# A change to a kernel

A Trainium2 kernel in Tile. Each change is traced through the code before it is run; then its result is given, and at the end why.

## The inputs

From the reference program:

~~~python
kernel_name = 'mk_perceiver_d2_seqx_r4_b8f390'
~~~

The reference program's inputs, by name, type and shape:

~~~text
x: float32 [16, 64, 256]
ctx_1024: float32 [16, 1601, 256]
mask_BxS_ik1: int32 [16, 64]
L0_xattn_Wq: float32 [256, 256]
L0_xattn_bq: float32 [256]
L0_xattn_Wk: float32 [256, 256]
L0_xattn_bk: float32 [256]
L0_xattn_Wv: float32 [256, 256]
L0_xattn_bv: float32 [256]
L0_xattn_Wfc: float32 [256, 256]
L0_xattn_bfc: float32 [256]
L0_attn_W_DQ: float32 [128, 16]
L0_attn_W_UQ: float32 [16, 128]
L0_attn_W_DKV: float32 [256, 16]
L0_attn_W_UKV: float32 [32, 256]
L0_attn_W_QR: float32 [64, 16]
L0_attn_W_KR: float32 [64, 16]
L0_attn_W_O: float32 [16, 16]
L0_attn_q_norm_w: float32 [16]
L0_attn_k_norm_w: float32 [16]
L0_ffn_tile_sigs: float32 [8, 32]
L0_ffn_W: float32 [8, 256, 256]
L0_ffn_b: float32 [8, 256]
L1_xattn_Wq: float32 [256, 256]
L1_xattn_bq: float32 [256]
L1_xattn_Wk: float32 [256, 256]
L1_xattn_bk: float32 [256]
L1_xattn_Wv: float32 [256, 256]
L1_xattn_bv: float32 [256]
L1_attn_W_in: float32 [2056, 256]
L1_attn_conv_w: float32 [512, 1, 4]
L1_attn_conv_b: float32 [512]
L1_attn_A_log: float32 [8, 64]
L1_attn_D: float32 [8]
L1_attn_dt_bias: float32 [8]
L1_attn_W_out: float32 [256, 512]
L1_ffn_gate_w: float32 [64, 256]
L1_ffn_gate_bias: float32 [64]
L1_ffn_We_gate: float32 [64, 256, 128]
L1_ffn_We_up: float32 [64, 256, 128]
L1_ffn_We_down: float32 [64, 128, 256]
L1_ffn_Ws_gate: float32 [256, 128]
L1_ffn_Ws_up: float32 [256, 128]
L1_ffn_Ws_down: float32 [128, 256]
~~~

## The kernel

This version passes the check below. Parts that the changes do not touch are left out, as marked.

~~~python
import math
from contextlib import ExitStack
import numpy as np
import concourse.bass as bass
import concourse.tile as tile
from concourse import mybir
from concourse._compat import with_exitstack
F32 = mybir.dt.float32
I32 = mybir.dt.int32
U32 = mybir.dt.uint32
AF = mybir.ActivationFunctionType
ALU = mybir.AluOpType
AX = mybir.AxisListType
PSUM = bass.MemoryType.PSUM
P = 128
B, S, D = 16, 64, 256
NTOK = B * S
NG = NTOK // P
SK = 1601
KC = 12
KMAIN = KC * P
KREM = SK - KMAIN
H, HD = 16, 16
NT_FFN = 8
NL = 6
NH, DS = 8, 64
DI = 512
E, F, TOPK = 64, 128, 8
CAP = 192
NBLK = 6
NQUAD = E // 4
QROWS = NBLK * P
NSLOT = NQUAD * QROWS
NOSLOT = 1 << 14
DX = D + 2 * TOPK
NAHEAD, NPE = 5, 4
BIG = 3.0e38
EPS_RMS = 1.1920929e-07
_COLS = {}
def _layout(parts):
    at = 0
    for name, width in parts:
        _COLS[name] = (at, width)
        at += width
    return at
NCONST = _layout(
# ... lines 47 to 70 left out
    def put(name, a):
        at, width = _COLS[name]
        c[: a.shape[0], at : at + width] = a.reshape(a.shape[0], width)
# ... lines 74 to 113 left out
def _bc(ap, axis, n):
    v = ap.unsqueeze(axis)
    shape = list(v.shape)
    shape[axis] = n
    return v.to_broadcast(shape)
@with_exitstack
def perceiver_kernel(ctx: ExitStack, tc: tile.TileContext, a: dict, consts: bass.AP, out: bass.AP):
    nc = tc.nc
    V, A, G, T = nc.vector, nc.scalar, nc.gpsimd, nc.tensor
    cst = ctx.enter_context(tc.tile_pool(name="cst", bufs=1))
    small = ctx.enter_context(tc.tile_pool(name="small", bufs=4))
    ct = cst.tile([P, NCONST1], F32, name="ct")
    nc.sync.dma_start(out=ct, in_=consts[:, 0:NCONST1])
    def const(name, rows=P):
        at, width = _COLS[name]
        return ct[:rows, at : at + width]
    def const2(name):
        at, width = _COLS[name]
        return ct2[:, at - NCONST2 : at - NCONST2 + width]
    ident = const("ident")
    dram = ctx.enter_context(tc.tile_pool(name="dram", bufs=1, space=bass.MemoryType.DRAM))
    xbuf = dram.tile([NSLOT, DX], F32, name="xbuf")
    ybuf = dram.tile([NTOK * TOPK, D], F32, name="ybuf")
    x = cst.tile([P, NG, D], F32, name="x")
    nc.scalar.dma_start(out=x, in_=a["x"].rearrange("b s d -> (b s) d").rearrange("(g p) d -> p g d", p=P))
    neghalf = cst.tile([P, 32], F32, name="neghalf")
    G.memset(neghalf, -0.5)
    ones = cst.tile([1, P], F32, name="ones")
    G.memset(ones, 1.0)
    zero = cst.tile([P, DX // 2], F32, name="zero")
# ... lines 144 to 146 left out
    def clear(lo, hi):
        nc.sync.dma_start(out=xbuf0[:, 2 * lo : 2 * hi, :], in_=_bc(zero, 1, 2 * (hi - lo)))
        lo, hi = (n * NTOK * TOPK // NSLOT for n in (lo, hi))
        nc.sync.dma_start(out=ybuf0[:, 2 * lo : 2 * hi, :], in_=_bc(zero[:, 0 : D // 2], 1, 2 * (hi - lo)))
    flip = [0]
    def evac(dst, src):
        flip[0] ^= 1
        if flip[0]:
            V.tensor_copy(dst, src)
        else:
            A.copy(dst, src)
    def layernorm(src, name, xn, parted=False):
        st = small.tile([P, 6], F32, tag="ln_st", name=f"st_{name}")
        V.bn_stats(st, src)
        mv = small.tile([P, 2], F32, tag="ln_mv", name=f"mv_{name}")
        V.bn_aggr(mv, st)
        ve = small.tile([P, 1], F32, tag="ln_ve", name=f"ve_{name}")
        V.tensor_scalar(ve, mv[:, 1:2], 1e-5, None, ALU.add)
        rs = small.tile([P, 1], F32, tag="ln_rs", name=f"rs_{name}")
        G.tensor_tensor(rs, ve, neghalf[:, 0:1], ALU.pow)
        if parted:
            src, to = src.rearrange("p (k c) -> p k c", c=2), xn.rearrange("p (c k) -> p k c", c=2)
        else:
            to = xn
        V.tensor_scalar(to, src, mv[:, 0:1], rs, ALU.subtract, ALU.mult)
        return xn
    ps_b = ctx.enter_context(tc.tile_pool(name="ps_b", bufs=8, space=PSUM))
    def psb(shape, name):
        return ps_b.tile(shape, F32, tag="b", name=name)
    pst = psm = psb
    def drive(*kinds):
        now, holder = 0.0, None
        state = [{"limit": limit, "todo": list(makers), "active": []} for limit, makers in kinds]
        while True:
            for k in state:
                while k["todo"] and sum(not c["tail"] for c in k["active"]) < k["limit"]:
                    k["active"].append({"gen": k["todo"].pop(0)(), "at": now, "want": False, "tail": False, "of": k["active"]})
            active = [c for k in state for c in k["active"]]
            if not active:
                return
            free = [c for c in active if not c["want"] or holder in (None, id(c))]
            c = next((c for c in free if c["at"] <= now), None) or min(free, key=lambda c: c["at"])
            now = max(now, c["at"])
            if c["want"]:
                holder, c["want"] = id(c), False
# ... lines 192 to 196 left out
            now += cost
            c["at"] = now + gap
            c["want"] = sign == "want"
            c["tail"] = c["tail"] or sign == "tail"
# ... lines 201 to 203 left out
    sw = {"done": 0, "routed": 0}
    segd = dram.tile([NG * NH, (NL + 1) * P], F32, name="segd")
    def until(test):
        while not test():
            yield 0, 0.5
    def inlet(g, tile1, tile2):
        yield from until(lambda: "winT" in sw)
        xnT, winT = sw["xnT"], sw["winT"]
        tk = slice(g * P, (g + 1) * P)
        xn = layernorm(x[:, g, :], f"ss{g}", tile1([P, D], f"xn_ss{g}"))
        yield 0, 2.8
        pt = pst([P, 2, P], f"psx_ss{g}")
        for c in range(2):
            T.transpose(pt[:, c, :], xn[:, c * P : (c + 1) * P], ident)
        evac(xnT[:, :, tk], pt)
        yield 0.3, 0.6
        pm = psm([P, 4, P], f"ps_xi_{g}")
        for j in range(4):
            for c in range(2):
                T.matmul(pm[:, j, :], lhsT=winT[:, c, j, :], rhs=xnT[:, c, tk], start=c == 0, stop=c == 1)
        xp = sw["xps"][g % 2]
        A.copy(xp[:, :, :, 3 : S + 3], pm.rearrange("p j (b t) -> p j b t", b=2))
        pm = psm([P, NH], f"ps_dt_{g}")
        for c in range(2):
            T.matmul(pm, lhsT=xnT[:, c, tk], rhs=sw["wdtT"][:, c, :], start=c == 0, stop=c == 1)
        V.tensor_tensor(sw["dtr"][:, g, :], pm, sw["dtb"], ALU.add)
        xc = tile2([P, 4, 2, S], f"xc_{g}")
        for j in range(4):
            A.activation(xc[:, j, :, :], xp[:, j, :, 0:S], AF.Identity, bias=sw["cbh"][:, j : j + 1], scale=sw["cwh"][:, j, 0:1])
        for j in range(4):
            for k in range(1, 4):
                V.scalar_tensor_tensor(xc[:, j, :, :], xp[:, j, :, k : k + S], sw["cwh"][:, j, k : k + 1], xc[:, j, :, :], ALU.mult, ALU.add)
        xcf = xc.rearrange("p j b t -> p (j b t)")
        th = tile2([P, 512], f"xth_{g}")
        A.activation(th, xcf, AF.Tanh)
        V.scalar_tensor_tensor(xcf, th, 1.0, xcf, ALU.add, ALU.mult)
        yield 2.2, 5.5
        pt = pst([P, 4, P], f"ps_xt_{g}")
        for j in range(4):
            T.transpose(pt[:, j, :], xcf[:, j * P : (j + 1) * P], ident)
        evac(sw["xtok"][:, g, :], pt.rearrange("p j k -> p (j k)"))
        sw["done"] += 1
        yield 0.55, 0
    def sums(lo, hi):
        yield from until(lambda: sw["done"] >= hi)
        dv = sw["dtr"][:, lo:hi, :].rearrange("p g n -> p (g n)")
        n = (hi - lo) * NH
        def sp(name):
            return sw["pool"].tile([P, n], F32, tag=f"sp_{name}", name=f"sp_{name}_{lo}")
# ... lines 253 to 273 left out
        sg = sw["pool"].tile([n, (NL + 1) * P], F32, tag="sg", name=f"sg_{lo}")
# ... lines 275 to 281 left out
    with ExitStack() as p1:
        w1 = p1.enter_context(tc.tile_pool(name="w1", bufs=1))
        wrk = p1.enter_context(tc.tile_pool(name="wk", bufs=2))
        even = ExitStack()
        cxa = even.enter_context(tc.tile_pool(name="cxa", bufs=2, side="right"))
        setup = p1.enter_context(ExitStack())
        stg = setup.enter_context(tc.tile_pool(name="stg", bufs=4))
        cxb = []
        def tile1(shape, name):
            return wrk.tile(shape, F32, tag="k", bufs=14, name=name)
        def tile2(shape, name):
            return wrk.tile(shape, F32, tag="d", bufs=9, name=name)
        cns, cTs = {}, {}
        def load_ctx(b):
            if b >= B:
                return
            if b in (0, 1, 5, 6, 9, 12, 13):
                cn = cxa.tile([P, KC + 1, D], F32, tag="cn", name=f"cn_{b}")
            else:
                cn = cxb[0].tile([P, KC + 1, D], F32, tag="cn", bufs=3, name=f"cn_{b}")
            nc.sync.dma_start(out=cn[:, 0:KC, :], in_=a["ctx_1024"][b, 0:KMAIN, :].rearrange("(p c) d -> p c d", c=KC))
            nc.sync.dma_start(out=cn[0:KREM, KC, :], in_=a["ctx_1024"][b, KMAIN:SK, :])
            cns[b] = cn
        def turn_ctx(b):
            cn = cns[b]
            cT = (cxb[0] if b // 2 % 2 else cxa).tile([P, 2, SK], F32, tag="cT", bufs=2, name=f"cT_{b}")
            cTs[b] = cT
            for q in range(KC // 4):
                for c in range(2):
                    ps = pst([P, 4, P], f"psc_{b}_{c}_{q}")
                    for j in range(4):
                        T.transpose(ps[:, j, :], cn[:, 4 * q + j, c * P : (c + 1) * P], ident)
                    evac(cT[:, c, q * 512 : (q + 1) * 512], ps.rearrange("p j k -> p (j k)"))
                    yield 0.55, 0
            ps = pst([P, 2, KREM], f"psr_{b}")
            for c in range(2):
                T.transpose(ps[:, c, :], cn[0:KREM, KC, c * P : (c + 1) * P], ident[0:KREM, 0:KREM])
            evac(cT[:, :, KMAIN:SK], ps)
            yield 0.2, 0
        rows = stg.tile([28, P], F32, tag="rows", bufs=1, name="rows")
        at = [0]
        where = {}
        def add_rows(name, src):
            n = src.shape[0]
            nc.scalar.dma_start(out=rows[at[0] : at[0] + n, :], in_=src)
            where[name] = at[0]
            at[0] += n
        for name in ("L0_xattn_bq", "L0_xattn_bk", "L0_xattn_bv", "L1_xattn_bq", "L1_xattn_bk", "L1_attn_conv_b"):
            add_rows(name, a[name].rearrange("(r p) -> r p", p=P))
        add_rows("L1_attn_A_log", a["L1_attn_A_log"].rearrange("(r n) s -> r (n s)", n=2))
        for name in ("L0_attn_q_norm_w", "L0_attn_k_norm_w"):
            src = a[name]
            nc.scalar.dma_start(
                out=rows[at[0] : at[0] + 1, :].rearrange("r (h d) -> r h d", d=HD),
                in_=_bc(src.unsqueeze(0), 1, 8),
            )
            where[name] = at[0]
            at[0] += 1
        nrow = at[0]
        ps = pst([P, 28], "ps_rows")
        T.transpose(ps[:, 0:nrow], rows[0:nrow, :], ident[0:nrow, 0:nrow])
        cols = cst.tile([P, 28], F32, name="cols")
        V.tensor_copy(cols[:, 0:nrow], ps[:, 0:nrow])
        def col(name, j=0, n=1):
            return cols[:, where[name] + j : where[name] + j + n]
        mi = stg.tile([NG, P], I32, tag="mi", bufs=1, name="mi")
        nc.scalar.dma_start(out=mi, in_=a["mask_BxS_ik1"].rearrange("b s -> (b s)").rearrange("(g p) -> g p", p=P))
        mf = stg.tile([NG, P], F32, tag="mf", bufs=1, name="mf")
# ... lines 350 to 352 left out
        scl0 = cst.tile([P, NG], F32, name="scl0")
        V.tensor_scalar(scl0, ps, 1.0 / 16.0, None, ALU.mult)
        scl1 = cst.tile([P, NG], F32, name="scl1")
        G.memset(scl1, 1.0 / 16.0)
        def load_w(name, pool=stg, tag="wl"):
            t = pool.tile([P, 2, D], F32, tag=tag, name=f"w_{name}")
            nc.sync.dma_start(out=t, in_=a[name].rearrange("(c p) d -> p c d", p=P))
            return t
        def transposed(w, name):
            o = stg.tile([P, 2, D], F32, tag="wT", bufs=2, name=f"wT_{name}")
            for c in range(2):
                pt = pst([P, 2, P], f"pswT_{name}_{c}")
                for r in range(2):
                    T.transpose(pt[:, r, :], w[:, r, c * P : (c + 1) * P], ident)
                evac(o[:, c, :], pt.rearrange("p r k -> p (r k)"))
            return o
        def product(lhs, rhs, name):
            o = w1.tile([P, 2, D], F32, tag=f"pr_{name}", name=f"pr_{name}")
            pm = psm([P, 2, D], f"pspr_{name}")
            for c in range(2):
                for k in range(2):
                    T.matmul(pm[:, c, :], lhsT=lhs[:, k, c * P : (c + 1) * P], rhs=rhs[:, k, :], start=k == 0, stop=k == 1)
            evac(o, pm)
            return o
        def vecs(lhs, rhs_cols, name):
            o = w1.tile([P, 2], F32, tag=f"vc_{name}", name=f"vc_{name}")
            pm = psm([P, 2], f"psvc_{name}")
            for c in range(2):
                for k in range(2):
                    T.matmul(pm[:, c : c + 1], lhsT=lhs[:, k, c * P : (c + 1) * P], rhs=rhs_cols[:, k : k + 1], start=k == 0, stop=k == 1)
            V.tensor_copy(o, pm)
            return o
        def dot_all(u, v, name):
            o = w1.tile([P, 1], F32, tag=f"dt_{name}", name=f"dt_{name}")
            ub = stg.tile([P, 2, P], F32, tag="ub", bufs=1, name=f"ub_{name}")
            V.tensor_copy(ub, _bc(u, 2, P))
            pm = psm([P, 1], f"psdt_{name}")
            for k in range(2):
                T.matmul(pm, lhsT=ub[:, k, :], rhs=v[:, k : k + 1], start=k == 0, stop=k == 1)
            V.tensor_copy(o, pm)
            return o
# ... lines 394 to 397 left out
        bfc = stg.tile([1, D], F32, tag="brow", bufs=1, name="bfc")
# ... lines 399 to 405 left out
        bvb = stg.tile([P, 2, P], F32, tag="ub", bufs=1, name="bvb")
# ... lines 407 to 410 left out
        T.matmul(pm, lhsT=ones, rhs=bfc, start=False, stop=True)
        m0 = w1.tile([P, D], F32, name="m0")
        V.tensor_copy(m0, pm)
        wts = {"a": (A0, bA0, u0, s0, M0, m0)}
        def load_L1():
            wq, wk = (load_w(f"L1_xattn_{n}") for n in ("Wq", "Wk"))
            M1 = load_w("L1_xattn_Wv", w1, "L1v")
            m1 = w1.tile([P, D], F32, name="m1")
# ... lines 419 to 429 left out
            yield 2.0, 0
            wts["b"] = (A1, bA1, u1, s1, M1, m1)
        def cross(g, lay):
            Aw, bA, u, s, M, m = wts[lay]
            scl = (scl0 if lay == "a" else scl1)[:, g : g + 1]
            nm = f"{lay}_{g}"
            xs = x[:, g, :]
            xn = layernorm(xs, f"xa{nm}", tile1([P, D], f"xn_{nm}"))
# ... lines 438 to 452 left out
            cc = small.tile([P, 1], F32, tag="cc", name=f"cc_{nm}")
            V.tensor_tensor(cc, pc, s, ALU.add)
            yield 1.3, 0.2, "want"
            mx4 = small.tile([P, 4], F32, tag="mx4", name=f"mx4_{nm}")
            scs, pas = [], []
            for j in range(4):
# ... lines 459 to 469 left out
                V.reduce_max(mx4[:, j : j + 1], sc, AX.X)
                scs.append(sc)
                if j < 3:
                    yield 1.75, 0
            mx = small.tile([P, 1], F32, tag="mx", name=f"mx_{nm}")
            V.reduce_max(mx, mx4, AX.X)
            tot = small.tile([P, 1], F32, tag="tot", name=f"tot_{nm}")
            V.tensor_tensor(tot, mx, cc, ALU.add)
            off = small.tile([P, 1], F32, tag="off", name=f"off_{nm}")
            V.tensor_scalar(off, cc, tot, scl, ALU.subtract, ALU.mult)
            sm4 = small.tile([P, 4], F32, tag="sm4", name=f"sm4_{nm}")
            for j in range(4):
                n = min(512, SK - 512 * j)
                pa = tile2([P, n], f"pa_{nm}_{j}")
                A.activation(pa, scs[j], AF.Exp, bias=off, scale=scl, accum_out=sm4[:, j : j + 1])
                pas.append(pa)
            yield 0.3, 2.0, "free"
            sm = small.tile([P, 1], F32, tag="sm", name=f"sm_{nm}")
            V.reduce_sum(sm, sm4, AX.X)
            ri = small.tile([P, 1], F32, tag="ri", name=f"ri_{nm}")
# ... lines 490 to 492 left out
            def turn(j):
                n = min(512, SK - 512 * j)
                k = (n + P - 1) // P
                pt = pst([min(n, P), k, P], f"pspa_{nm}_{j}")
                for i in range(k):
                    T.transpose(pt[:, i, :], pas[j][:, i * P : min(n, (i + 1) * P)], ident)
                paT = tile2([min(n, P), k, P], f"paT_{nm}_{j}")
                evac(paT, pt)
                paTs[j] = paT
            def weigh(j, i):
                k, r = 4 * j + i, P if j < 3 else KREM
                for b in range(2):
                    T.matmul(
                        po[b * 64 : (b + 1) * 64, :],
                        lhsT=paTs[j][:, i, b * 64 : (b + 1) * 64],
                        rhs=cns[2 * g + b][0:r, k, :],
                        start=k == 0,
                        stop=k == KC,
                    )
# ... lines 512 to 519 left out
                        yield 1.05, 0
                yield 1.05, 0
                if j < 2:
                    turn(j + 2)
                    yield 0.5, 0
            weigh(3, 0)
            yield 0.5, 0.6
            o = tile1([P, D], f"o_{nm}")
            A.activation(o, po, AF.Copy, scale=ri)
            pt = pst([P, 2, P], f"poT_{nm}")
            for c in range(2):
                T.transpose(pt[:, c, :], o[:, c * P : (c + 1) * P], ident)
            oT = tile1([P, 2, P], f"oT_{nm}")
# ... lines 533 to 539 left out
        def turned(xn, name):
            ps = psb([P, 2, P], f"psx_{name}")
            for c in range(2):
                T.transpose(ps[:, c, :], xn[:, c * P : (c + 1) * P], ident)
            dst = tile1([P, 2, P], f"xnT_{name}")
            evac(dst, ps)
            return dst
        def rep(src, k, n, name):
            o = stg.tile([k, 8, n], F32, tag="rep", bufs=4, name=f"rep_{name}")
            V.tensor_copy(o, _bc(src, 1, 8))
            return o.rearrange("k h n -> k (h n)")
        def load_mla():
            bd = const("bd")
            dq = stg.tile([P, HD], F32, tag="dq", bufs=1, name="dq")
            nc.scalar.dma_start(out=dq, in_=a["L0_attn_W_DQ"])
            uq = stg.tile([HD, P], F32, tag="uq", bufs=1, name="uq")
            nc.scalar.dma_start(out=uq, in_=a["L0_attn_W_UQ"])
            dkv = stg.tile([P, 2, HD], F32, tag="dkv", bufs=1, name="dkv")
            nc.scalar.dma_start(out=dkv, in_=a["L0_attn_W_DKV"].rearrange("(c p) d -> p c d", p=P))
            ukv = stg.tile([2 * HD, 2 * P], F32, tag="ukv", bufs=1, name="ukv")
            nc.scalar.dma_start(out=ukv, in_=a["L0_attn_W_UKV"])
            qr = stg.tile([64, HD], F32, tag="qr", bufs=1, name="qr")
            nc.scalar.dma_start(out=qr, in_=a["L0_attn_W_QR"])
            kr = stg.tile([64, HD], F32, tag="kr", bufs=1, name="kr")
            nc.scalar.dma_start(out=kr, in_=a["L0_attn_W_KR"])
            wo = stg.tile([HD, HD], F32, tag="wo", bufs=1, name="wo")
            nc.scalar.dma_start(out=wo, in_=a["L0_attn_W_O"])
            nw = stg.tile([P, 2, 8, HD], F32, tag="nw", bufs=1, name="nw")
# ... lines 568 to 570 left out
            yield 0, 0
            pt = pst([P, 128], "ps_mla")
            T.transpose(pt[:, 0:16], uq, ident[0:16, 0:16])
            for c in range(2):
                T.transpose(pt[:, 16 + 32 * c : 48 + 32 * c], ukv[:, c * P : (c + 1) * P], ident[0:32, 0:32])
            T.transpose(pt[0:HD, 80:96], wo, ident[0:16, 0:16])
            ut = stg.tile([P, 80], F32, tag="ut", bufs=1, name="ut")
            V.tensor_copy(ut, pt[:, 0:80])
            woT = stg.tile([HD, HD], F32, tag="woT", bufs=1, name="woT")
# ... lines 580 to 582 left out
            wqk = w1.tile([P, 3, P], F32, name="wqk")
            wvo = w1.tile([P, P], F32, name="wvo")
            wkr = w1.tile([P, P], F32, name="wkr")
# ... lines 586 to 602 left out
            avT = stg.tile([HD, HD], F32, tag="avT", bufs=1, name="avT")
# ... lines 604 to 608 left out
            vbs = [w1.tile([P, 2, 4, 34], F32, name=f"vb{i}") for i in range(4)]
            for vb in vbs:
                V.tensor_copy(vb[:, :, :, 32:34], _bc(_bc(const("nsel"), 1, 4), 1, 2))
            wts["m"] = (wqk, wvo, wkr, vbs)
            yield 0.3, 0
        def mla(g):
            wqk, wvo, wkr, vbs = wts["m"]
            xs = x[:, g, :]
            xn = layernorm(xs, f"ml{g}", tile1([P, D], f"xn_ml{g}"))
# ... lines 618 to 620 left out
            pqs = []
            sq = tile2([P, 2, 2 * P], f"msq_{g}")
            for c in range(2):
                pq = psm([P, 3 * P], f"mq_{g}_{c}")
# ... lines 625 to 627 left out
            ms = small.tile([P, 32], F32, tag="mms", name=f"mms_{g}")
            V.reduce_sum(ms, sq.rearrange("p c (n d) -> p (c n) d", d=HD), AX.X)
            me = small.tile([P, 32], F32, tag="mme", name=f"mme_{g}")
            V.tensor_scalar(me, ms, 1.0 / HD, EPS_RMS, ALU.mult, ALU.add)
            rr = small.tile([P, 32], F32, tag="mrr", name=f"mrr_{g}")
            V.tensor_scalar(rr.bitcast(I32), me.bitcast(I32), -0.5, 1597463007.0, ALU.mult, ALU.add)
            for i in range(4):
                t = small.tile([P, 32], F32, tag="mt", name=f"mt_{g}_{i}")
# ... lines 636 to 695 left out
            for i in range(2):
# ... lines 697 to 704 left out
                mx = small.tile([P, 8], F32, tag="mmx", name=f"mmx_{g}_{i}")
# ... lines 706 to 731 left out
            ri = small.tile([P, 8, 2], F32, tag="mri", name=f"mri_{g}")
# ... lines 733 to 742 left out
        def load_ffn():
            sg = stg.tile([NT_FFN, 32], F32, tag="sg", bufs=1, name="sg")
            nc.scalar.dma_start(out=sg, in_=a["L0_ffn_tile_sigs"])
            bs = stg.tile([NT_FFN, D], F32, tag="bs", bufs=1, name="bs")
            nc.scalar.dma_start(out=bs, in_=a["L0_ffn_b"])
            pos = stg.tile([NT_FFN, 32], F32, tag="sgp", bufs=1, name="sgp")
            V.tensor_scalar(pos, sg, 0.0, None, ALU.is_gt)
            sgn = stg.tile([NT_FFN, 32], F32, tag="sgn", bufs=1, name="sgn")
            V.scalar_tensor_tensor(sgn, sg, 0.0, pos, ALU.is_lt, ALU.subtract, reverse1=True)
            pt = pst([32, NT_FFN], "ps_sg")
            T.transpose(pt, sgn, ident[0:NT_FFN, 0:NT_FFN])
            sgT = stg.tile([32, NT_FFN], F32, tag="sgT", bufs=1, name="sgT")
# ... lines 755 to 758 left out
            mx = stg.tile([P, 1], F32, tag="rmx", bufs=1, name="rmx")
            V.reduce_max(mx, pm, AX.X)
            key = stg.tile([P, NT_FFN], F32, tag="rkey", bufs=1, name="rkey")
            V.scalar_tensor_tensor(key, pm, mx, const("rev"), ALU.is_ge, ALU.mult)
            km = stg.tile([P, 1], F32, tag="rkm", bufs=1, name="rkm")
            V.reduce_max(km, key, AX.X)
            oh = stg.tile([P, NT_FFN], F32, tag="roh", bufs=1, name="roh")
            V.tensor_scalar(oh, key, km, None, ALU.is_equal)
            yield 0.2, 1.2
            pt = pst([NT_FFN, P], "ps_oh")
            T.transpose(pt, oh, ident)
            ohT = stg.tile([NT_FFN, P], F32, tag="ohT", bufs=1, name="ohT")
# ... lines 771 to 774 left out
            fb = w1.tile([P, D], F32, name="fb")
            V.tensor_copy(fb, pm)
            sel = stg.tile([NT_FFN, NT_FFN, P], F32, tag="sel", bufs=1, name="sel")
            V.tensor_copy(sel, _bc(ident[0:NT_FFN, 0:NT_FFN], 2, P))
            ohb = w1.tile([P, NT_FFN, P], F32, name="ohb")
            for half in range(2):
                pm = psm([P, 4, P], f"ps_ohb{half}")
                for j in range(4):
                    T.matmul(pm[:, j, :], lhsT=sel[:, half * 4 + j, :], rhs=ohT, start=True, stop=True)
                evac(ohb[:, half * 4 : half * 4 + 4, :], pm)
            yield 1.5, 0
            fw = w1.tile([P, NT_FFN, 2, D], F32, name="fw")
            for t in range(NT_FFN):
                wl = stg.tile([P, 2, D], F32, tag="wl", name=f"fwl_{t}")
                nc.sync.dma_start(out=wl, in_=a["L0_ffn_W"][t].rearrange("(c p) d -> p c d", p=P))
                for c in range(2):
                    pt = pst([P, 2, P], f"ps_fw_{t}_{c}")
                    for r in range(2):
                        T.transpose(pt[:, r, :], wl[:, r, c * P : (c + 1) * P], ident)
                    evac(fw[:, t, c, :], pt.rearrange("p r k -> p (r k)"))
                yield 0.6, 0.3
            wts["f"] = (fw, ohb, fb)
        def ffn(g):
            fw, ohb, fb = wts["f"]
            xs = x[:, g, :]
            xn = layernorm(xs, f"ff{g}", tile1([P, D], f"xn_ff{g}"))
# ... lines 801 to 806 left out
            for h in range(4):
                xm = tile2([P, 2, 2, P], f"fxm_{g}_{h}")
                V.tensor_tensor(xm, _bc(xnT, 1, 2), _bc(ohb[:, 2 * h : 2 * h + 2, :], 2, 2), ALU.mult)
                for t in range(2):
                    for c in range(2):
# ... lines 812 to 817 left out
                        )
                yield 1.0 if h else 1.0, 0
            V.tensor_tensor(xs, py, xb, ALU.add)
            yield 0, 0.4
        def chain(g):
            yield from turn_ctx(2 * g)
            yield from turn_ctx(2 * g + 1)
            if g:
                load_ctx(2 * g + 2)
                load_ctx(2 * g + 3)
                clear(12 * g, 12 * g + 12)
            yield from cross(g, "a")
            while "ready" not in wts:
                yield 0, 0.5
            yield from mla(g)
            yield from ffn(g)
            yield from cross(g, "b")
            wts["chains"] = g + 1
        def prepare():
            yield from load_L1()
            yield from load_mla()
            yield from load_ffn()
            setup.close()
            cxb.append(p1.enter_context(tc.tile_pool(name="cxb", bufs=2)))
            load_ctx(2)
            load_ctx(3)
            clear(0, 12)
            wts["ready"] = True
        def prepare_ssm():
            yield from until(lambda: wts.get("chains") == NG - 1)
            even.close()
            keep = ctx.enter_context(tc.tile_pool(name="keep", bufs=1, side="right", reuse_waits="tile"))
            ssm_w = p2.enter_context(tc.tile_pool(name="ssm_w", bufs=1, side="right", reuse_waits="tile"))
            st2 = p1.enter_context(tc.tile_pool(name="st2", bufs=1, side="right", reuse_waits="tile"))
            W_in = a["L1_attn_W_in"]
            heads = W_in[2 * DI :, :].rearrange("(j q r) d -> j q r d", q=2, r=2 * DS + 1)
            sw["xtok"] = keep.tile([P, NG, DI], F32, name="xtok")
            sw["xnT"] = keep.tile([P, 2, NTOK], F32, name="xnTm")
            winT = ssm_w.tile([P, 2, 16, P], F32, name="winT")
            wdt = st2.tile([NH, D], F32, tag="wdt", bufs=1, name="wdt")
            nc.scalar.dma_start(out=wdt, in_=W_in[2 * DI :, :].rearrange("(n r) d -> n r d", r=2 * DS + 1)[:, 2 * DS, :])
            cw = ssm_w.tile([P, 4, 4], F32, name="cw")
            nc.scalar.dma_start(out=cw, in_=a["L1_attn_conv_w"].rearrange("(c p) o k -> p c (o k)", p=P))
            dtb = sw["dtb"] = ssm_w.tile([P, NH], F32, name="dtb")
            nc.scalar.dma_start(out=dtb, in_=a["L1_attn_dt_bias"].partition_broadcast(P))
            cwh = sw["cwh"] = ssm_w.tile([P, 4, 4], F32, name="cwh")
            V.tensor_scalar(cwh, cw, 0.5, None, ALU.mult)
            cbh = sw["cbh"] = ssm_w.tile([P, 4], F32, name="cbh")
            V.tensor_scalar(cbh, col("L1_attn_conv_b", 0, 4), 0.5, None, ALU.mult)
            sw["pool"] = ssm_w
            sw["kmat"] = ssm_w.tile([P, (NL + 1) * P], F32, name="kmat")
            nc.scalar.dma_start(out=sw["kmat"], in_=consts[:, NCONST1 : NCONST1 + (NL + 1) * P])
            sw["dtr"] = ssm_w.tile([P, NG, NH], F32, name="dtr")
            xps = sw["xps"] = [ssm_w.tile([P, 4, 2, S + 3], F32, name=f"xp{i}") for i in range(2)]
            for xp in xps:
                G.memset(xp[:, :, :, 0:3], 0.0)
            for q in range(4):
                w = st2.tile([P, 4, D], F32, tag="wl2", name=f"wl_{q}")
                if q < 2:
                    nc.sync.dma_start(out=w, in_=W_in[q * DI : (q + 1) * DI, :].rearrange("(r p) d -> p r d", p=P))
                else:
                    for i in range(2):
                        nc.sync.dma_start(
                            out=w[i * 64 : (i + 1) * 64, :, :],
                            in_=heads[:, i, (q - 2) * DS : (q - 1) * DS, :].rearrange("j s d -> s j d"),
                        )
                for c in range(2):
                    pt = pst([P, 4, P], f"ps_win_{q}_{c}")
                    for j in range(4):
                        T.transpose(pt[:, j, :], w[:, j, c * P : (c + 1) * P], ident)
                    dst = winT[:, c, 4 * q : 4 * q + 4, :]
                    if q == 1:
                        A.activation(dst, pt, AF.Copy, scale=0.5)
                    else:
                        evac(dst, pt)
                    yield 0.55, 0
            wdtT = sw["wdtT"] = ssm_w.tile([P, 2, NH], F32, name="wdtT")
            pt = pst([P, 2, NH], "ps_wdt")
            for c in range(2):
                T.transpose(pt[:, c, :], wdt[:, c * P : (c + 1) * P], ident[0:NH, 0:NH])
            V.tensor_copy(wdtT, pt)
            sw["winT"] = winT
            yield 0.2, 0
        def maker(gen, *args):
            return lambda: gen(*args)
        drive(
            (2, [maker(chain, 0), prepare] + [maker(chain, g) for g in range(1, NG)]),
            (1, [prepare_ssm]),
            (2, [maker(inlet, g, tile1, tile2) for g in range(4)]),
            (1, [maker(sums, 0, 4)]),
        )
    cst2 = ctx.enter_context(tc.tile_pool(name="cst2", bufs=1))
    ct2 = cst2.tile([P, NCONST - NCONST2], F32, name="ct2")
    ring = ctx.enter_context(tc.tile_pool(name="ring", bufs=1))
    rt = ctx.enter_context(tc.tile_pool(name="rt", bufs=1))
    rts = ctx.enter_context(tc.tile_pool(name="rts", bufs=2))
    loaded = []
    def load_shared():
        w = ring.tile([P, 3 * D], F32, name="wsh")
        for i, n in enumerate(("gate", "up", "down")):
            v = a[f"L1_ffn_Ws_{n}"]
            nc.sync.dma_start(out=w[:, i * D : (i + 1) * D], in_=v if i == 2 else v.rearrange("(p c) f -> p (c f)", c=2))
        loaded.append(w)
    xtok, xnTm = sw["xtok"], sw["xnT"]
    xr = xtok[:, :, 0:D]
    wt = rt.tile([P, NG, E], F32, name="wt")
    key = rt.tile([P, NG, E], F32, name="key")
    k8 = xtok[:, :, D : D + TOPK]
    idx = rt.tile([P, NG, TOPK], I32, name="idx")
    seen = rt.tile([P, E], F32, name="seen")
    most = rt.tile([P, 1], I32, name="most")
    gw = rt.tile([E, D], F32, name="gw")
    gb = rt.tile([P, E], F32, name="gb")
    gwT = rt.tile([P, 2, E], F32, name="gwT")
    scatters, arrivals = [], []
    def load_route():
        nc.scalar.dma_start(out=gw, in_=a["L1_ffn_gate_w"])
        nc.scalar.dma_start(out=gb, in_=a["L1_ffn_gate_bias"].partition_broadcast(P))
        gwp = rt.tile([E, 2, P], F32, name="gwp")
        V.tensor_copy(gwp.rearrange("e c k -> e k c"), gw.rearrange("e (k c) -> e k c", c=2))
        pt = pst([P, 2, E], "ps_gw")
        for c in range(2):
            T.transpose(pt[:, c, :], gwp[:, c, :], ident[0:E, 0:E])
        V.tensor_copy(gwT, pt)
    posts = []
    def post(n):
        for g, k in [posts.pop(0) for _ in range(min(n, len(posts)))]:
# ... lines 945 to 954 left out
            tc.add_to_no_dep_group("rows", sct.ins)
            scatters.append(sct)
    def route(g):
        def tmp(shape, name):
            return rts.tile(shape, F32, tag=name, name=f"{name}_{g}")
        tk = slice(g * P, (g + 1) * P)
        layernorm(x[:, g, :], f"mo{g}", xr[:, g, :], parted=True)
        yield 0, 2.8
        pt = pst([P, 2, P], f"psx_mo{g}")
        for c in range(2):
            T.transpose(pt[:, c, :], xr[:, g, c * P : (c + 1) * P], ident)
# ... lines 966 to 971 left out
        sig = tmp([P, E], "sig")
        A.activation(sig, pl, AF.Exp, scale=-1.0)
        V.tensor_scalar(sig, sig, 1.0, None, ALU.add)
        V.reciprocal(sig, sig)
# ... lines 976 to 1009 left out
        T.matmul(pp, lhsT=const2("before"), rhs=sel, start=True, stop=g == 0)
# ... lines 1011 to 1021 left out
        V.tensor_scalar(idx[:, g, :], k8[:, g, :], -1.0, float(NOSLOT), ALU.mult, ALU.add)
        if g == NG - 1:
            pn = psm([P, E], "ps_most")
            T.matmul(pn, lhsT=const2("ones"), rhs=seen, start=True, stop=False)
            T.matmul(pn, lhsT=const2("ones"), rhs=sel, start=False, stop=True)
            V.reduce_max(most, pn, AX.X)
        elif g == 0:
            V.tensor_copy(seen, sel)
        else:
            V.tensor_tensor(seen, seen, sel, ALU.add)
        posts.extend((g, k) for k in range(TOPK))
        if g >= NG - 2:
            post(len(posts))
        V.tensor_tensor(wt[:, g, :], sel, sig, ALU.mult)
# ... lines 1036 to 1041 left out
    with p2:
        w2 = p2.enter_context(tc.tile_pool(name="w2", bufs=1, reuse_waits="tile"))
        wrk = p2.enter_context(tc.tile_pool(name="wrk3", bufs=2, reuse_waits="tile"))
        winT = sw["winT"]
        nc.scalar.dma_start(out=ct2, in_=consts[:, NCONST2:NCONST])
        lvl = const2("lvl").rearrange("p (l k) -> p l k", l=NL).bitcast(U32)
        Db = w2.tile([P, NH], F32, name="Db")
        nc.scalar.dma_start(out=Db, in_=a["L1_attn_D"].partition_broadcast(P))
        wo = wrk.tile([P, 2, DI], F32, tag="pc", name="wo2")
        nc.scalar.dma_start(out=wo, in_=a["L1_attn_W_out"].rearrange("(r p) d -> p r d", p=P))
        load_shared()
        woT = w2.tile([P, 4, D], F32, name="woT2")
        Ac = w2.tile([P, 4], F32, name="Ac")
        A.activation(Ac, col("L1_attn_A_log", 0, 4), AF.Exp)
        V.tensor_scalar(Ac, Ac, BIG, -1.0, ALU.min, ALU.mult)
        pbs = [w2.tile([P, NL, 4, P], F32, name=f"pb{i}") for i in range(2)]
        gts = [w2.tile([P, NH, P], F32, name=f"gt{i}") for i in range(2)]
        for t in pbs + gts:
            G.memset(t, 0.0)
        def half(v, lev, side):
            h = 1 << lev
            return v.rearrange("p j (k u h) -> p j k u h", u=2, h=h)[:, :, :, side, :]
        def outward():
            load_route()
            for h in range(2):
                pt = pst([P, 2, 2, P], f"ps_wo_{h}")
                for j in range(2):
                    for r in range(2):
                        T.transpose(pt[:, j, r, :], wo[:, r, (2 * h + j) * P : (2 * h + j + 1) * P], ident)
                evac(woT[:, 2 * h : 2 * h + 2, :], pt.rearrange("p j r k -> p j (r k)"))
            yield 1.3, 0
        def scan(g):
            pb, gt = pbs[g % 2], gts[g % 2]
            tk = slice(g * P, (g + 1) * P)
            yield from until(lambda: sw["summed"] > g)
            e = wrk.tile([P, 4, NL + 1, P], F32, tag="e", name=f"e_{g}")
            src = segd.rearrange("(g j q) k -> g q j k", j=4, q=2)
            for q in range(2):
                nc.sync.dma_start(
                    out=e[q * 64 : (q + 1) * 64, :, :, :].rearrange("p j l k -> p j (l k)"),
                    in_=src[g, q].partition_broadcast(64),
                )
            dts = e[:, :, NL, :]
            for j in range(4):
                A.activation(e[:, j, 0:NL, :], e[:, j, 0:NL, :], AF.Exp, scale=Ac[:, j : j + 1])
            yield 0, 12.0
            pm = psm([P, 4, P], f"ps_B_{g}")
            for j in range(4):
                for c in range(2):
                    T.matmul(pm[:, j, :], lhsT=winT[:, c, 8 + j, :], rhs=xnTm[:, c, tk], start=c == 0, stop=c == 1)
            bt = wrk.tile([P, 4, P], F32, tag="bt", name=f"bt_{g}")
            V.tensor_tensor(bt, pm, dts, ALU.mult)
            yield 1.8, 0
            pm = psm([P, 4, P], f"ps_C_{g}")
            for j in range(4):
                for c in range(2):
                    T.matmul(pm[:, j, :], lhsT=winT[:, c, 12 + j, :], rhs=xnTm[:, c, tk], start=c == 0, stop=c == 1)
            cT = wrk.tile([P, 4, P], F32, tag="cT2", name=f"cT_{g}")
            A.copy(cT, pm)
            yield 1.8, 0
            pm = psm([P, DI], f"ps_z_{g}")
            for c in range(2):
                T.matmul(
                    pm,
                    lhsT=xnTm[:, c, tk],
                    rhs=winT[:, c, 4:8, :].rearrange("p j k -> p (j k)"),
                    start=c == 0,
                    stop=c == 1,
                )
            zt = wrk.tile([P, DI], F32, tag="zt", name=f"zt_{g}")
            A.activation(zt, pm, AF.Tanh)
            pc = wrk.tile([P, NL, 4, 64], F32, tag="pc", name=f"pc_{g}")
# ... lines 1114 to 1120 left out
            pd = wrk.tile([P, 4, P], F32, tag="pd", name=f"pd_{g}")
# ... lines 1122 to 1148 left out
            dg = wrk.tile([P, NH], F32, tag="dg", name=f"dg_{g}")
            V.tensor_tensor(dg, pm, Db, ALU.add)
            yt = wrk.tile([P, DI], F32, tag="yt", name=f"yt_{g}")
# ... lines 1152 to 1159 left out
            yield 1.8, 1.6
            pt = pst([P, 4, P], f"ps_yT_{g}")
            for j in range(4):
                T.transpose(pt[:, j, :], yt[:, j * P : (j + 1) * P], ident)
            yT = wrk.tile([P, 4, P], F32, tag="yT", name=f"yT_{g}")
            A.copy(yT, pt)
            yield 0.55, 0.7
            pm = psm([P, D], f"ps_o_{g}")
            for j in range(4):
                T.matmul(pm, lhsT=yT[:, j, :], rhs=woT[:, j, :], start=j == 0, stop=j == 3)
            V.tensor_tensor(x[:, g, :], x[:, g, :], pm, ALU.add)
            yield 2.0, 0.5, "tail"
            yield from route(g)
        def shared():
            w = loaded[0]
            wg, wu = (w[:, i * D : (i + 1) * D].rearrange("p (c f) -> p c f", c=2) for i in range(2))
            wd = w[:, 2 * D : 3 * D]
            for q in range(4):
                yield from until(lambda: sw["routed"] >= 2 * q + 2)
                tk = slice(q * 256, (q + 1) * 256)
                pe = psb([P, 2, 256], f"ps_se_{q}")
# ... lines 1181 to 1183 left out
                th = wide("xth")([P, 256], f"th_s{q}")
                A.activation(th, pe[:, 0, :], AF.Tanh, scale=0.5)
                hT = wide("xc")([P, 256], f"hT_s{q}")
                V.scalar_tensor_tensor(hT, th, 1.0, pe[:, 0, :], ALU.add, ALU.mult)
# ... lines 1188 to 1194 left out
        def wide(tag):
            return lambda shape, name: wrk.tile(shape, F32, tag=tag, name=name)
        def wtile2(shape, name):
            return wide("xth" if name.startswith("xth") else "xc")(shape, name)
        drive(
            (2, [maker(inlet, g, wide("xn"), wtile2) for g in range(4, NG)]),
            (1, [maker(sums, 4, NG)]),
            (2, [maker(scan, g) for g in range(NG)]),
            (1, [outward, shared]),
        )
    hid = ctx.enter_context(tc.tile_pool(name="hid", bufs=3, reuse_waits="tile"))
    def after(i, others):
        for o in others:
            tc.add_manual_dep(i.ins, o.ins.name, mybir.DependencyInfo(mybir.DependencyClass.Sync, mybir.DependencyReason.DATA), reason="rows")
    wqs, xgs, goals, xTs, hTs, yos, pys = [], [], [], [], {}, {}, {}
    def wide_slot(name):
        return hid.tile([P, 4, 3 * D], F32, tag="wq", bufs=NAHEAD, name=name)
    def load_quad(q):
        w = wide_slot(f"wq_{q}")
        for i, n in enumerate(("gate", "up", "down")):
            v = a[f"L1_ffn_We_{n}"][4 * q : 4 * q + 4]
            v = v.rearrange("e p d -> p e d") if i == 2 else v.rearrange("e (p c) f -> p e (c f)", c=2)
            nc.sync.dma_start(out=w[:, :, i * D : (i + 1) * D], in_=v)
        wqs.append(w)
    def fetch(q):
        xg = hid.tile([P, NBLK, DX], F32, tag="xg", bufs=3, name=f"xg_{q}")
        after(nc.sync.dma_start(out=xg, in_=xbuf[q * QROWS : (q + 1) * QROWS, :].rearrange("(p s) d -> p s d", p=P)), scatters)
        mine = hid.tile([P, NBLK, TOPK], F32, tag="mine", bufs=2, name=f"mine_{q}")
        V.scalar_tensor_tensor(mine, xg[:, :, D : D + TOPK], float(q * QROWS), _bc(const2("own"), 2, TOPK), ALU.add, ALU.is_equal)
        V.tensor_tensor(mine, mine, xg[:, :, D + TOPK : DX], ALU.mult)
        left = hid.tile([P, NBLK], F32, tag="left", bufs=2, name=f"left_{q}")
        V.reduce_sum(left, mine, AX.X)
        goal = hid.tile([P, NBLK], I32, tag="goal", bufs=4, name=f"goal_{q}")
        V.tensor_scalar(goal, left, -1.0, float(NOSLOT), ALU.mult, ALU.add)
        xgs.append(xg)
        goals.append(goal)
        xTs.append(hid.tile([P, 4, 2, CAP], F32, tag="xT", bufs=2, name=f"xT_{q}"))
    def turn(q, part):
        pt = psb([P, 2, 2, P], f"ps_xT_{q}_{part}")
        xT = xTs[q]
        for s in range(2):
            for c in range(2):
                to = pt[:, c, s, :] if part == 2 else pt[:, s, c, :]
                T.transpose(to, xgs[q][:, 2 * part + s, c * P : (c + 1) * P], ident)
        if part == 2:
            A.copy(xT[:, :, :, P:CAP].rearrange("p i c k -> p c i k"), pt.rearrange("p c s (u k) -> p c (s u) k", u=2))
        else:
            V.tensor_copy(xT[:, 2 * part : 2 * part + 2, :, 0:P], pt)
    def up(e):
        q, i = divmod(e, 4)
        pe = psb([P, 2, CAP], f"ps_ee_{e}")
        for j in range(2):
            for c in range(2):
                w = wqs[q][:, i, j * D + c * F : j * D + (c + 1) * F]
                T.matmul(pe[:, j, :], lhsT=w, rhs=xTs[q][:, i, c, :], start=c == 0, stop=c == 1)
        hg = hid.tile([P, CAP], F32, tag="hg", name=f"hg_{e}")
        A.activation(hg, pe[:, 0, :], AF.Silu)
        hT = hid.tile([P, CAP], F32, tag="hT", bufs=5, name=f"hT_{e}")
        V.tensor_tensor(hT, hg, pe[:, 1, :], ALU.mult)
        hTs[e] = hT
# ... lines 1255 to 1267 left out
    def down(e):
        q, i = divmod(e, 4)
        if i % 2 == 0:
            pys[e // 2] = psb([P, 2, D], f"ps_ey_{e}")
            yos[e // 2] = hid.tile([P, 3, D], F32, tag="yo", bufs=4, name=f"yo_{e}")
        py, yo = pys[e // 2], yos[e // 2]
# ... lines 1274 to 1285 left out
    def weights(g):
        eq = hid.tile([P, TOPK, E], F32, tag="eq", bufs=1, name=f"eq_{g}")
        V.tensor_tensor(eq, _bc(key[:, g, :], 1, TOPK), _bc(k8[:, g, :], 2, E), ALU.is_equal)
        V.tensor_tensor(eq, eq, _bc(wt[:, g, :], 1, TOPK), ALU.mult)
        w8 = hid.tile([P, TOPK], F32, tag="w8", bufs=NG, name=f"w8_{g}")
        V.reduce_sum(w8, eq, AX.X)
        w8s.append(w8)
        dg = hid.tile([P, NPE, P], F32, tag="dgl", bufs=NG, name=f"dgl_{g}")
        V.tensor_tensor(dg, _bc(ident, 1, NPE), _bc(w8[:, 0:NPE], 2, P), ALU.mult)
        dgs.append(dg)
# ... lines 1296 to 1318 left out
    def collect(g):
        yg = wide_slot(f"yg_{g}").rearrange("p e d -> p (e d)")[:, 0 : TOPK * D]
        after(nc.sync.dma_start(out=yg, in_=rows[g]), arrivals)
        ygs.append(yg.rearrange("p (k d) -> p k d", k=TOPK))
    for g in range(NAHEAD):
        collect(g)
    for g in range(NG):
        py = psb([P, D], f"ps_sum_{g}")
        for k in range(NPE):
            T.matmul(py, lhsT=dgs[g][:, k, :], rhs=ygs[g][:, k, :], start=k == 0, stop=k == NPE - 1)
        acc = hid.tile([P, D], F32, tag="acc", bufs=3, name=f"acc_{g}")
# ... lines 1330 to 1336 left out
    with tc.If(n > CAP):
        with tc.For_i(0, E) as e:
            wg2 = hid.tile([P, 2 * F], F32, tag="dg", bufs=1, name="dg")
            wu2 = hid.tile([P, 2 * F], F32, tag="du", bufs=1, name="du")
            wg, wu = (t.rearrange("p (c f) -> p c f", c=2) for t in (wg2, wu2))
            wd = hid.tile([P, D], F32, tag="dd", bufs=1, name="dd")
# ... lines 1343 to 1345 left out
            we = hid.tile([P, NG], F32, tag="dw", bufs=1, name="dw")
            V.tensor_copy(we, wt[:, :, bass.ds(e, 1)].rearrange("p g e -> p (g e)"))
            for q in range(4):
# ... lines 1349 to 1353 left out
                hg = hid.tile([P, 256], F32, tag="hg", name=f"hg_d{q}")
                A.activation(hg, pe[:, 0, :], AF.Silu)
                hT = hid.tile([P, 256], F32, tag="hT", bufs=5, name=f"hT_d{q}")
# ... lines 1357 to 1365 left out
_INS = [
# ... lines 1367 to 1376 left out
def kernel(**inputs):
# ... lines 1378 to 1381 left out
    for name in _INS:
        v = np.ascontiguousarray(inputs[name])
        arrays[f"in_{name}_dram"] = v
        args[name] = nc.dram_tensor(f"in_{name}_dram", v.shape, mybir.dt.from_np(v.dtype), kind="ExternalInput").ap()
    arrays["consts_dram"] = _constants()
    consts = nc.dram_tensor("consts_dram", (P, NCONST), F32, kind="ExternalInput").ap()
    out = nc.dram_tensor("out_0_dram", (B, S, D), F32, kind="ExternalOutput").ap()
# ... lines 1389 to 1393 left out
~~~

## The check

Each version is built for the chip and then run in the instruction-level simulator with its race detector on. The run must end, and the outputs must be finite and agree with the reference within bounds. A version can fail by a data race, a semaphore race, a deadlock, NaN or inf, wrong values, a read of memory that it has not written, or a refusal by the build. The simulator fills memory that was never written with NaN and refuses most reads of bytes that still belong to an earlier tile. Tile gives a tile its slot at its first write; tiles of one tag take their slots in the order in which the code first writes them, while other ready work may be reordered; a deadlock over slots is found when the kernel is built.

## Change 1, to the kernel above

~~~diff
--- before.py
+++ after.py
@@ -230,14 +230,17 @@
         xc = tile2([P, 4, 2, S], f"xc_{g}")
         for j in range(4):
             A.activation(xc[:, j, :, :], xp[:, j, :, 0:S], AF.Identity, bias=sw["cbh"][:, j : j + 1], scale=sw["cwh"][:, j, 0:1])
+        yield 2.2, 0.6
         for j in range(4):
             for k in range(1, 4):
                 V.scalar_tensor_tensor(xc[:, j, :, :], xp[:, j, :, k : k + S], sw["cwh"][:, j, k : k + 1], xc[:, j, :, :], ALU.mult, ALU.add)
+            if j < 3:
+                yield 0, 0.8
         xcf = xc.rearrange("p j b t -> p (j b t)")
         th = tile2([P, 512], f"xth_{g}")
         A.activation(th, xcf, AF.Tanh)
         V.scalar_tensor_tensor(xcf, th, 1.0, xcf, ALU.add, ALU.mult)
-        yield 2.2, 5.5
+        yield 0, 2.2
         pt = pst([P, 4, P], f"ps_xt_{g}")
         for j in range(4):
             T.transpose(pt[:, j, :], xcf[:, j * P : (j + 1) * P], ident)
@@ -523,6 +526,7 @@
                     turn(j + 2)
                     yield 0.5, 0
             weigh(3, 0)
+            wts["weighed"] = g, lay
             yield 0.5, 0.6
             o = tile1([P, D], f"o_{nm}")
             A.activation(o, po, AF.Copy, scale=ri)
@@ -844,13 +848,30 @@
             clear(0, 12)
             wts["ready"] = True
         def prepare_ssm():
+            W_in = a["L1_attn_W_in"]
+            heads = W_in[2 * DI :, :].rearrange("(j q r) d -> j q r d", q=2, r=2 * DS + 1)
+            wls = []
+            def load_in(i):
+                q, r = divmod(i, 2)
+                w = tile2([P, 2, D], f"wl_{i}")
+                wls.append(w)
+                if q < 2:
+                    at = q * DI + r * 256
+                    nc.sync.dma_start(out=w, in_=W_in[at : at + 256, :].rearrange("(r p) d -> p r d", p=P))
+                else:
+                    for h in range(2):
+                        nc.sync.dma_start(
+                            out=w[h * 64 : (h + 1) * 64, :, :],
+                            in_=heads[2 * r : 2 * r + 2, h, (q - 2) * DS : (q - 1) * DS, :].rearrange("j s d -> s j d"),
+                        )
+            yield from until(lambda: wts.get("weighed") == (NG - 2, "b"))
+            for i in range(4):
+                load_in(i)
             yield from until(lambda: wts.get("chains") == NG - 1)
             even.close()
             keep = ctx.enter_context(tc.tile_pool(name="keep", bufs=1, side="right", reuse_waits="tile"))
             ssm_w = p2.enter_context(tc.tile_pool(name="ssm_w", bufs=1, side="right", reuse_waits="tile"))
             st2 = p1.enter_context(tc.tile_pool(name="st2", bufs=1, side="right", reuse_waits="tile"))
-            W_in = a["L1_attn_W_in"]
-            heads = W_in[2 * DI :, :].rearrange("(j q r) d -> j q r d", q=2, r=2 * DS + 1)
             sw["xtok"] = keep.tile([P, NG, DI], F32, name="xtok")
             sw["xnT"] = keep.tile([P, 2, NTOK], F32, name="xnTm")
             winT = ssm_w.tile([P, 2, 16, P], F32, name="winT")
@@ -871,26 +892,19 @@
             xps = sw["xps"] = [ssm_w.tile([P, 4, 2, S + 3], F32, name=f"xp{i}") for i in range(2)]
             for xp in xps:
                 G.memset(xp[:, :, :, 0:3], 0.0)
-            for q in range(4):
-                w = st2.tile([P, 4, D], F32, tag="wl2", name=f"wl_{q}")
-                if q < 2:
-                    nc.sync.dma_start(out=w, in_=W_in[q * DI : (q + 1) * DI, :].rearrange("(r p) d -> p r d", p=P))
+            for i in range(8):
+                pt = pst([P, 2, 2, P], f"ps_win_{i}")
+                for c in range(2):
+                    for j in range(2):
+                        T.transpose(pt[:, c, j, :], wls[i][:, j, c * P : (c + 1) * P], ident)
+                dst = winT[:, :, 2 * i : 2 * i + 2, :]
+                if i // 2 == 1:
+                    A.activation(dst, pt, AF.Copy, scale=0.5)
                 else:
-                    for i in range(2):
-                        nc.sync.dma_start(
-                            out=w[i * 64 : (i + 1) * 64, :, :],
-                            in_=heads[:, i, (q - 2) * DS : (q - 1) * DS, :].rearrange("j s d -> s j d"),
-                        )
-                for c in range(2):
-                    pt = pst([P, 4, P], f"ps_win_{q}_{c}")
-                    for j in range(4):
-                        T.transpose(pt[:, j, :], w[:, j, c * P : (c + 1) * P], ident)
-                    dst = winT[:, c, 4 * q : 4 * q + 4, :]
-                    if q == 1:
-                        A.activation(dst, pt, AF.Copy, scale=0.5)
-                    else:
-                        evac(dst, pt)
-                    yield 0.55, 0
+                    evac(dst, pt)
+                if i < 4:
+                    load_in(i + 4)
+                yield 0.55, 0.3
             wdtT = sw["wdtT"] = ssm_w.tile([P, 2, NH], F32, name="wdtT")
             pt = pst([P, 2, NH], "ps_wdt")
             for c in range(2):
@@ -933,6 +947,7 @@
     def load_route():
         nc.scalar.dma_start(out=gw, in_=a["L1_ffn_gate_w"])
         nc.scalar.dma_start(out=gb, in_=a["L1_ffn_gate_bias"].partition_broadcast(P))
+    def turn_route():
         gwp = rt.tile([E, 2, P], F32, name="gwp")
         V.tensor_copy(gwp.rearrange("e c k -> e k c"), gw.rearrange("e (k c) -> e k c", c=2))
         pt = pst([P, 2, E], "ps_gw")
@@ -1063,6 +1078,8 @@
             return v.rearrange("p j (k u h) -> p j k u h", u=2, h=h)[:, :, :, side, :]
         def outward():
             load_route()
+            yield 0, 14.0
+            turn_route()
             for h in range(2):
                 pt = pst([P, 2, 2, P], f"ps_wo_{h}")
                 for j in range(2):
~~~

### Trace

Step 1, the diff in order.
- `inlet`: yields inserted between the ACT affine, the four VectorE groups and the tanh, so `xp` and `xc` live over more yields.
- `cross`: records `wts["weighed"] = g, lay`.
- `prepare_ssm`, start: eight half-size W_in tiles, tag "d" of pool `wk` (9 slots). Four are loaded before `even.close()`.
- `prepare_ssm`, loop: eight trips. PSUM tile [P,2,2,P], destination `winT[:, :, 2i:2i+2, :]`; tag "wl2" is gone.
- `load_route` is split; `turn_route` writes `gwT`.
- `outward`: `yield 0, 14.0` now stands before `turn_route` and the writes of `woT`.

Step 2, W_in indices. For i=0, q=0 and r=0: rows 0..255, with block j holding rows 128j+p, go to winT blocks 0 and 1. For i=3, q=1 and r=1: `at` = 512+256 = 768, going to blocks 6 and 7; the old code put rows 512+128·2.. there too. For i=7, q=3 and r=1: `heads[2:4, h, 64:128]` goes to blocks 14 and 15, as the old j=2,3 did. Scale 0.5 applies for `i // 2 == 1`, blocks 4 to 7, the old q==1. Values are kept.

Step 3, shapes and space. `pt` is 2·2·128·4 = 2048 bytes, one bank, fp32, and each transpose writes a disjoint 128-column part. `dst` is [P,2,2,128], the shape of `pt`. VectorE and ScalarE may read PSUM and write SBUF. A `wl` tile is 512 fp32, the same as `xc`, `pa` and `msq`, so tag "d" does not grow. `st2` shrinks.

Step 4, can tag "d" deadlock? At weighed == (6,"b"), `weigh(3, 0)` of chain 6 is already traced, so its `pa` and `paT` tiles have had their last read. Only chain 7 remains, since eight chains exist. Its cross holds at most pa_0..3 plus paT_0, five tiles; pa_0 ends with `turn(0)`, so paT_1 makes at most five again, and `turn(j + 2)` follows the weighing of paT_j. At most five plus four `wl` tiles is nine, which `bufs=9` allows. In the loop, `load_in(i + 4)` comes after the transposes of `wls[i]`, so four remain held. Most of `mla` is left out, so its count cannot be formed; `ffn` shows one `xm` at a time. Inlets wait for "winT", set after the last `wl` read. No cycle shows in the printed lines.

Step 5, can the equality test be missed? The value (6,"b") lasts until chain 7 writes (7,"a") or (7,"b"). `prepare_ssm` polls with gap 0.5 but comes after the chains in `drive`'s list. The score phase is exclusive through "want" and "free", and costs three yields of 1.75 and then a gap of 2.0. If chain 7 scores after chain 6 has freed the lock, that gap of 2.0 gives a poll before it weighs, unless chain 6 is still weighing then; in that case chain 6's later gap 0.6 leaves chain 7's own weighing steps ahead. Two chains separated by a whole scoring phase rarely end so close. A miss is conceivable but no printed line shows one.

Step 6, pool lifetime. `even.close()` closes `cxa` only; chain 7's cn_14, cn_15 and cT use `cxb` (14//2 % 2 = 1). The `wl` tiles are in `wk`, which lives to the end of `p1`. The sync DMAs into `wl` have Tile's waits on the slots' former readers; the transposes wait for the DMAs.

Step 7, `xps[g % 2]` across yields. Could inlet g+2 overwrite `xp` before inlet g has read it? That needs inlet g+1 to finish first and inlet g+2 to pass its gaps 2.8 and 0.6. If winT appears between the polls of inlets 0 and 1, inlet 1 leads by about one poll. Inlet 0 stands earlier in the active list and needs only gaps of 0.8, so it finishes its reads before inlet 2's `A.copy(xp...)`. Closed by the list order and the 2.8 gap.

Step 8, second phase tag "xc", two slots. Inlets 4 and 5 hold one each; 6 and 7 follow on completion. `hT_s` comes only after `routed >= 2`, which needs two scans that start with a gap of 12.0. The inlet's summed gap goes from 8.9 to 8.6, so this order hardly moves.

Step 9, `outward`. Is `woT` written before scan 0's `rhs=woT[:, j, :]`, and `gwT` before `route(0)`? `outward` is ready at 14 and is last in the list; it runs only when every other generator is in a gap. Inlets 4 and 5 end near 14.4 and 14.9, then 6 and 7 start with gap 2.8. Scans 0 and 1 are ready at 12. Scan 0 does B and C with gap 0, then z and the left-out level work. In the first gaps of scan 0 after that, scan 1 has B and C with gap 0 to fill them. The printed last gaps of scan 0, 1.6 and 0.7, are each shorter than a scan 1 step of 1.8. So the turn of `outward` depends on gaps in scan's left-out lines, where the work for `pc` over six levels and for `pd` lies. If those gaps are long enough for both scans to rest together once, one turn suffices, because both writes happen in a single step.

Step 10, correction to step 9's weight: the printed lines neither prove nor refute that turn. Tile would honour whatever order is traced; a read traced before its write would be of a tile not yet written.

Step 11, load route data. `gw` arrives by a scalar-queue DMA and `turn_route` reads it through a Tile-tracked wait, so the delay adds no race. `gb` is unchanged.

Step 12, weighing. Indices, slots, PSUM and engines hold. The riskiest new access is scan 0's read of `woT` after the delayed `outward`; next comes the equality poll on "weighed". No fault is established by printed lines. The forecast is a pass, with real doubt on the `woT` order, whose failure would be an unwritten read.

Verdict before the run: it passes the check (chance of passing: 64 in 100).

### Result

The version read memory that it had not written, or went out of bounds.

~~~text
RuntimeError: Attempt to read data for sbuf tensor woT2_5269 (id: 938) accessed memory that's potentially conflicting with
  - ohb_555 (line 783, id: 110)
~~~

## Trying a fix

Steps 9 and 10 found it: `woT2_5269` (id 938) is `woT`, read before `outward` writes it, in space once held by `ohb_555` (line 783, id 110). The new `yield 0, 14.0` set it off. Scans need an explicit gate on that turn.

~~~diff
--- before.py
+++ after.py
@@ -1087,4 +1087,5 @@
                         T.transpose(pt[:, j, r, :], wo[:, r, (2 * h + j) * P : (2 * h + j + 1) * P], ident)
                 evac(woT[:, 2 * h : 2 * h + 2, :], pt.rearrange("p j r k -> p j (r k)"))
+            sw["turned"] = True
             yield 1.3, 0
         def scan(g):
@@ -1117,4 +1118,5 @@
             A.copy(cT, pm)
             yield 1.8, 0
+            yield from until(lambda: "turned" in sw)
             pm = psm([P, DI], f"ps_z_{g}")
             for c in range(2):
~~~

Both scans now stop before `ps_z`, so `woT` and `gwT` are traced before any scan or `route` reads them. Polling gaps of 0.5 let `outward` run once the scans rest together. The gate also precedes `pc`, whose two slots include that of `wo2`, so `pc_1` comes after `wo` is read. No tile is added. The remaining risk is a hidden second fault, chiefly over slots in left-out lines. Chance of passing: 86 in 100.

The patched version passed the check.

The run confirms that gating `scan` on `sw["turned"]` ends the unwritten read; it ran in the simulator, not on a chip. The patch cures the fault and keeps the `yield 0, 14.0`. It gives up tracing the `ps_z` step of a scan ahead of `outward`. The test `wts.get("weighed") == (NG - 2, "b")` still rests on poll timing; a flag set once and never overwritten would mend that.

## Why change 1 failed

Tile orders accesses as they are traced, so a read traced before its write gets no wait for it; the message and the passing patch agree with this. Before the change, `outward` wrote `woT` in its first step, while each scan still had `yield 0, 12.0` ahead. A chip would be harmed: the matmul would multiply by stale first-phase bytes. On a chip: not run.

The trace in hindsight. Step 9 named the delayed write of `woT` against `rhs=woT[:, j, :]` and asked the right question. Step 12 then forecast a pass although nothing closed it: no flag and no `until` stood between them, only estimated gaps. In `drive`, `next((c for c in free if c["at"] <= now), None)` takes the first ready generator in list order, and `(1, [outward, shared])` comes last, so busy scans can hold it back. The yields in `scan` that decide how long are partly in left-out lines; that the read was traced first follows from the message and from the patch that passed.

Step 10 says that the printed lines do not prove the turn. But no printed line enforced it, and that should have set the odds. The patched version supplies such a line.

Step 7 rests on the same kind of support: it closes `xps` by list order and gaps, with no flag. A later `A.copy(xp...)` by another inlet would be ordered by Tile after reads already traced, but values would suffer if the reads were traced after it. The runs did not contradict its conclusion.

To carry over. When a change delays a producer inside a generator-driven trace, look for what makes each consumer's step come after it: a flag or `until`, program order in one generator, or a full count of the steps, since `drive` picks by fixed rules. An estimate over gaps that are not all known settles no order.
